# A change to a kernel

A Trainium2 kernel in raw Bass. Each change is traced through the code before it is run; then its result is given, and at the end why.

## The inputs

From the reference program:

~~~python
kernel_name = 'mk_conv_preact_d2_conv_nchw512_r4_e65bf3'
~~~

The reference program's inputs, by name, type and shape:

~~~text
x: float32 [32, 128, 56, 56]
L0_conv_w_offset: float32 [3, 1, 3]
L0_conv_w_deform: float32 [1, 1, 3]
L0_conv_b_deform: float32 [1]
L1_conv_k1_w: float32 [64, 128]
L1_conv_k1_b: float32 [64]
L1_conv_k1_g: float32 [64]
L1_conv_k1_be: float32 [64]
L1_conv_k1_m: float32 [64]
L1_conv_k1_v: float32 [64]
L1_conv_k2_w: float32 [64, 64]
L1_conv_k2_b: float32 [64]
L1_conv_k2_g: float32 [64]
L1_conv_k2_be: float32 [64]
L1_conv_k2_m: float32 [64]
L1_conv_k2_v: float32 [64]
L1_conv_q1_w: float32 [64, 128]
L1_conv_q1_b: float32 [64]
L1_conv_q1_g: float32 [64]
L1_conv_q1_be: float32 [64]
L1_conv_q1_m: float32 [64]
L1_conv_q1_v: float32 [64]
L1_conv_q2_w: float32 [64, 64]
L1_conv_q2_b: float32 [64]
L1_conv_q2_g: float32 [64]
L1_conv_q2_be: float32 [64]
L1_conv_q2_m: float32 [64]
L1_conv_q2_v: float32 [64]
L1_conv_v_w: float32 [64, 128]
L1_conv_v_b: float32 [64]
L1_conv_w_w: float32 [128, 64]
L1_conv_w_b: float32 [128]
~~~

## The kernel

This version passes the check below. Parts that the changes do not touch are left out, as marked.

~~~python
from contextlib import ExitStack
import concourse.bass as bass
from concourse import mybir
F32 = mybir.dt.float32
F32R = mybir.dt.float32r
I32 = mybir.dt.int32
ALU = mybir.AluOpType
ACT = mybir.ActivationFunctionType
P = 128
NIMG = 32
PAIR = 2
ROUNDS = (NIMG - 4) // PAIR
H = W = 56
HALO = 4
HD = 64
UROWS = 8
UNITS = H // UROWS
UPIX = UROWS * W
PROWS = H + 2 * HALO
PCOLS = W + 2 * HALO
SW = 7
STRIPS = W // SW
WIN = SW + 2 * HALO
CROWS = 8
CHUNKS = PROWS // CROWS
CPIX = CROWS * PCOLS
CKEYS = CROWS * WIN
VCOLS = HD + 1
TILES = 4 * STRIPS
TPG = 4
GROUPS = TILES // TPG
MAXQ = 16 * SW
GN = 4
EPS = 1e-5
NEG = -1e30
LN3 = 1.0986122886681098
TAPS = 3
def tile(k):
    band, strip = divmod(k, STRIPS)
    rows = min(16, H - 16 * band)
    return band, strip, rows, rows * SW
def window_chunks(k):
    band, _, rows, _ = tile(k)
    return range(2 * band, 2 * band + (rows + 2 * HALO) // CROWS)
Y_SLOT = [-20, -16, -12, -8, -4, 0, 5]
BAND_UNITS = [3, 5, 7, 7]
BAND_CHUNKS = [3, 5, 7, 8]
CH = dict(stats=13, aggr=20, c1=21, d1=22, c2=23, d3=24, p3=25, c3=26, d4=27, a4=28, p4=29, d6=31,
          a6=32, d7=33, p7=34, c4=35, d9=36, c5=37, d11=38, p11=39)
N_DG, N_PG, N_CG, N_AG = 12, 37, 5, 4
class Image:
    def __init__(self, offset, register=None):
        self.offset, self.register = offset, register
    def __add__(self, n):
        return Image(self.offset + n, self.register)
    def exists(self):
        return self.register is not None or 0 <= self.offset < NIMG
    def parity(self):
        return self.offset % 2
    def index(self):
        return self.offset if self.register is None else self.register * PAIR + self.offset
class Event:
    def __init__(self, sem, per, step=1):
        self.sem, self.per, self.step = sem, per, step
        self.before, self.here = 0, 0
    def next(self, n=1):
        self.here += n
        return self.sem
    def count(self, m, k):
        return max(0, m.offset // self.step * self.per + k - self.before)
    def end_part(self, rounds):
        self.before += self.here * rounds
        self.here = 0
def lagged(n, t, lag):
    return (n, t - lag) if t >= lag else (n + -1, t - lag + TILES)
def slots(first, last, drain=0, register=None):
    for o in range(first, last + 1):
        for t in range(TILES):
            yield Image(o, register), t
    for t in range(drain):
        yield Image(last + 1, register), t
def build(nc, x, par, w1, w2, wv, wo, bo, bv, wg, out):
    x_d = x.rearrange("n c p -> n c p")
    with ExitStack() as ctx:
        def sb(name, shape, dt=F32):
            return ctx.enter_context(nc.sbuf_tensor(name, shape, dt))
        def sem(name):
            return ctx.enter_context(nc.semaphore(name))
        ident = sb("ident", [P, P])
        ones = sb("ones", [P, P])
        group_avg = sb("group_avg", [P, P])
        band = sb("band", [P, TAPS, P])
        conv = sb("conv", [P, TAPS, P])
# ... lines 94 to 96 left out
        base_f = sb("base_f", [P, TAPS])
# ... lines 98 to 114 left out
        wvT = sb("wvT", [P, HD])
        woT = sb("woT", [P, 2, P])
        raw = sb("raw", [P, 2, H * W])
        x1 = sb("x1", [P, H, W])
        yp = sb("yp", [P, CHUNKS * CPIX])
        hid = sb("hid", [P, UROWS, W])
        tq = sb("tq", [P, UROWS, W])
        tk = sb("tk", [P, UPIX])
        qq = sb("qq", [P, TILES, MAXQ], F32R)
        kh = sb("kh", [P, CHUNKS * CPIX], F32R)
# ... lines 125 to 134 left out
        stats = sb("stats", [P, UNITS, 6])
        st = sb("st", [P, 2])
        g1 = sb("g1", [P, 48])
        hats = sb("hats", [P, TAPS, 2, P])
        hat_sum = sb("hat_sum", [P, P])
        diag = sb("diag", [P, P])
        junk = sb("junk", [P, P])
        ps_s = [ctx.enter_context(nc.psum_tensor(f"ps_s{i}", [P, 3, CKEYS], F32)) for i in range(2)]
        ps_t = [ctx.enter_context(nc.psum_tensor(f"ps_t{i}", [P, 512], F32)) for i in range(2)]
        ps_c = ctx.enter_context(nc.psum_tensor("ps_c", [P, 512], F32))
        ps_g = ctx.enter_context(nc.psum_tensor("ps_g", [P, 512], F32))
        ps_p = ctx.enter_context(nc.psum_tensor("ps_p", [P, 512], F32))
        ps_q = ctx.enter_context(nc.psum_tensor("ps_q", [P, 512], F32))
        def inside(buf, u, parts=slice(0, P)):
            a = buf[parts, CPIX * u:CPIX * u + 1]
            return bass.AP(a.tensor, a.offset + CROWS * HALO + HALO,
                           [list(a.ap[0]), [CPIX - HALO, 2], [1, HALO], [CROWS, W]])
        def halves(a):
            return a.rearrange("p (h r c) -> p h r c", h=2, c=W)
        def window(buf, c, strip, parts=slice(0, P)):
            return buf[parts, CPIX * c + CROWS * SW * strip:CPIX * c + CROWS * SW * strip + CKEYS]
        in_par, in_w = sem("in_par"), sem("in_w")
# ... lines 157 to 162 left out
        N_ID = 2
        N_BAND = N_ID + 1 + 3 + 4
        with nc.Block() as block:
            @block.sync
            def _(sp):
                sp.dma_start(par_s[:], par.rearrange("p (a b) -> p a b", a=3)).then_inc(in_par, 16)
                sp.dma_start(wg_s[:], wg.partition_broadcast(P)).then_inc(in_par, 16)
                for s, d in ((w1_s, w1), (w2_s, w2), (wv_s, wv), (wo_s, wo), (bo_s, bo), (bv_s, bv)):
                    sp.dma_start(s[:], d).then_inc(in_w, 16)
# ... lines 172 to 174 left out
                def done(instruction):
                    n[0] += 1
                    instruction.then_inc(g_const, 1)
                    gp.wait_ge(g_const, n[0])
# ... lines 179 to 195 left out
                def bn(instruction):
                    k[0] += 1
                    instruction.then_inc(g_bn, 1)
                    gp.wait_ge(g_bn, k[0])
# ... lines 200 to 277 left out
        def event(name, per, step=1):
            events.append(Event(sem(name), per, step))
            return events[-1]
# ... lines 281 to 296 left out
        h_ps = event("h_ps", UNITS)
        h_done = event("h_done", UNITS)
        q_ps = event("q_ps", UNITS)
        qh_done = event("qh_done", UNITS)
        k_ps = event("k_ps", UNITS)
        kh_done = event("kh_done", UNITS)
        ql_done = event("ql_done", UNITS)
        kl_done = event("kl_done", UNITS)
        v_ps = event("v_ps", CHUNKS)
        v_done = event("v_done", CHUNKS)
        bs_done = event("bs_done", UNITS)
        dg, pg, cg, ag = event("dg", N_DG), event("pg", N_PG), event("cg", N_CG), event("ag", N_AG)
        def units_at(n, t):
            for m, rel in ((n, t), (n + 1, t - TILES)):
                if m.exists():
                    for u, at in reversed(list(enumerate(Y_SLOT))):
                        if -1 <= rel - at <= 6:
                            yield m, u, rel - at
        def chain_at(n, t):
            for m, rel in ((n + 2, t), (n + 1, t + TILES)):
                if m.exists():
                    yield m, rel
        def query_tiles(u):
            b, half = divmod(u, 2)
            part = qq[:, STRIPS * b:STRIPS * (b + 1), UROWS * SW * half:UROWS * SW * (half + 1)]
            return part.rearrange("p s (r c) -> p r s c", c=SW)
        D, SQ, VE, R, T0, PL, POS, ZS, EX, GATE, RG, A_, M1, AV, D1, SQ1, VE1, R1, B_, YA, YB, M1G = (
            0, 1, 2, 3, 4, 5, 6, 9, 10, 11, 12, 13, 14, 15, 16, 17, 18, 19, 20, 21, 22, 23)
        X_A, X_B, Y_A, Y_B = 24, 26, 28, 30
        def col(c, n=1):
            return g1[:, c:c + n]
        def images(first, last, drain=0, register=None):
            with nc.Block() as block:
                @block.sync
                def _(sp):
                    def store(m, b):
                        rows = min(16, H - 16 * b)
                        sp.wait_ge(o_done.sem, o_done.count(m, 2 * b + 2))
                        sp.dma_start(out[m.index(), :, 16 * b * W:(16 * b + rows) * W],
                                     ost[:, b % 2, 0:rows, :].rearrange("p a b -> p (a b)")).then_inc(stored[b % 2].next(16), 16)
                    def slot(n, t):
                        if t == 5 and (n + -1).exists():
                            store(n + -1, 3)
                        m = n + 2
                        if t == 7 and m.exists():
                            if n.exists():
                                sp.wait_ge(x1_done.sem, x1_done.count(n, UNITS))
                                sp.wait_ge(y_done.sem, y_done.count(n, UNITS))
                            sp.dma_start(raw[:, m.parity(), :], x_d[m.index(), :, :]).then_inc(x_in[m.parity()].next(16), 16)
                        if t in (13, 21, 29) and n.exists():
                            store(n, (t - 13) // 8)
# ... lines 348 to 352 left out
                def _(pe):
                    def scores(n, t):
                        b, s, rows, _ = tile(t)
                        if t % STRIPS == 0:
                            pe.wait_ge(ql_done.sem, ql_done.count(n, BAND_UNITS[b]))
                            pe.wait_ge(kl_done.sem, kl_done.count(n, BAND_UNITS[b]))
                        pe.wait_ge(z_done.sem, z_done.count(n, t - 1))
                        chunks = window_chunks(t)
                        o = ps_s[t % 2][0:MAXQ, 0:len(chunks), :]
                        def keys(buf):
                            return buf[:].rearrange("p (c k) -> p c k", k=CPIX)[
                                :, chunks.start:chunks.stop, CROWS * SW * s:CROWS * SW * s + CKEYS]
                        nc.tensor.matmul(o, qq[:, t, :], keys(kh), start=True, stop=False)
                        nc.tensor.matmul(o, qq[0:HD, t, :], keys(kl), start=False,
                                         stop=True).then_inc(s_done.next(), 1)
                    def transposed(n, t):
                        _, _, rows, nq = tile(t)
                        pe.wait_ge(e_done.sem, e_done.count(n, t + 1))
                        pe.wait_ge(eT_done.sem, eT_done.count(n, t - 1))
                        for i in range(len(window_chunks(t))):
                            last = nc.tensor.transpose(ps_t[t % 2][0:CKEYS, i * nq:(i + 1) * nq],
                                                       e[0:nq, t % 2, i * CKEYS:(i + 1) * CKEYS], ident[0:nq, 0:nq])
                        last.then_inc(t_done.next(), 1)
# ... lines 376 to 388 left out
                    def context_transposed(n, g):
                        nq = tile(g * TPG)[3]
                        pe.wait_ge(cx_done.sem, cx_done.count(n, g + 1))
                        pe.wait_ge(o_done.sem, o_done.count(n, g))
                        for h in range(2):
                            last = nc.tensor.transpose(ps_g[:, h * nq:(h + 1) * nq],
                                                       cx[0:nq, 2 * h:2 * h + 2, :].rearrange("p a b -> p (a b)"),
                                                       ident[0:nq, 0:nq])
                        last.then_inc(cT_ps.next(), 1)
                    def output(n, g):
                        nq = tile(g * TPG)[3]
                        pe.wait_ge(cT_done.sem, cT_done.count(n, g + 1))
                        o = ps_g[:, 0:4 * nq].rearrange("p (h a q) -> p h a q", h=2, a=2)
                        for a in range(2):
                            last = nc.tensor.matmul(o[:, :, a, :], woT[:, a, :], cT[:, :, 0:nq], start=True, stop=True)
                        last.then_inc(o_ps.next(), 1)
                    def hidden(m, u):
                        pe.wait_ge(y_done.sem, y_done.count(m, u + 1))
                        pe.wait_ge(v_done.sem, v_done.count(m, u))
                        nc.tensor.matmul(ps_p[:, 0:UPIX], w1T[:], inside(yp, u), start=True,
                                         stop=True).then_inc(h_ps.next(), 1)
                    def query(m, u):
                        pe.wait_ge(h_done.sem, h_done.count(m, u + 1))
                        nc.tensor.matmul(ps_p[:, 0:UPIX], w2T[0:HD, :], hid[0:HD, :, :], start=True,
                                         stop=True).then_inc(q_ps.next(), 1)
                    def key(m, u):
                        pe.wait_ge(qh_done.sem, qh_done.count(m, u + 1))
                        nc.tensor.matmul(ps_p[:, 0:UPIX], w2T[HD:P, :], hid[HD:P, :, :], start=True,
                                         stop=True).then_inc(k_ps.next(), 1)
                    def values(m, c):
                        pe.wait_ge(y_done.sem, y_done.count(m, min(c + 1, UNITS)))
                        if c < UNITS:
                            pe.wait_ge(kh_done.sem, kh_done.count(m, c + 1))
                        else:
                            pe.wait_ge(v_done.sem, v_done.count(m, c))
                        for s in range(STRIPS):
                            last = nc.tensor.matmul(ps_p[0:CKEYS, s * HD:(s + 1) * HD], window(yp, c, s), wvT[:],
                                                    start=True, stop=True)
                        last.then_inc(v_ps.next(), 1)
                    def chain(m, at):
                        def avg(k, src, ready, to):
                            pe.wait_ge(dg.sem, dg.count(m, ready))
                            nc.tensor.matmul(ps_q[:, to:to + 1], group_avg[:], src, start=True,
                                             stop=True).then_inc(cg.next(), 1)
                        if at == CH["c1"]:
                            avg(1, st[:, 0:1], 1, 0)
                        if at == CH["c2"]:
                            avg(2, col(SQ), 3, 1)
                        if at == CH["c3"]:
                            pe.wait_ge(pg.sem, pg.count(m, 7))
                            for k in range(TAPS):
                                nc.tensor.matmul(ps_q[:, 4 + k:5 + k], conv[:, k, :], col(PL), start=True, stop=True)
                            nc.tensor.matmul(ps_q[:, P:2 * P], ones[:], diag[:], start=True, stop=True).then_inc(cg.next(), 1)
                        if at == CH["c4"]:
                            pe.wait_ge(pg.sem, pg.count(m, 20))
                            nc.tensor.matmul(ps_q[:, 2:3], group_avg[:], col(M1), start=True, stop=True).then_inc(cg.next(), 1)
                        if at == CH["c5"]:
                            avg(5, col(SQ1), 11, 3)
                    def slot(n, t):
                        if n.exists():
                            scores(n, t)
                        for lag, work in ((1, transposed), (2, context)):
                            m, k = lagged(n, t, lag)
                            if m.exists():
                                work(m, k)
                        m, k = lagged(n, t, 6)
                        if k % TPG == 0 and m.exists():
                            context_transposed(m, k // TPG)
                        m, k = lagged(n, t, 8)
                        if k % TPG == 0 and m.exists():
                            output(m, k // TPG)
                        for m, u, since in units_at(n, t):
                            if since == 1:
                                hidden(m, u)
                            if since == 2:
                                query(m, u)
                            if since == 3:
                                key(m, u)
                            if since == 4:
                                values(m, u)
                            if since == 5 and u == UNITS - 1:
                                values(m, u + 1)
                        for m, at in chain_at(n, t):
                            chain(m, at)
# ... lines 473 to 475 left out
                def _(act):
                    def exponentials(n, t):
                        _, _, rows, nq = tile(t)
                        keys = (rows + CROWS) * WIN
                        act.wait_ge(z_done.sem, z_done.count(n, t + 1))
                        act.wait_ge(t_done.sem, t_done.count(n, t - 1))
                        nc.scalar.activation(e[0:nq, t % 2, 0:keys], z[0:nq, t % 2, 0:keys], ACT.Exp,
                                             bias=zmin[0:nq, t % 2:t % 2 + 1], scale=-1.0).then_inc(e_done.next(), 1)
                    def copy(n, t):
                        _, _, _, nq = tile(t)
                        cols = nq * len(window_chunks(t))
                        act.wait_ge(t_done.sem, t_done.count(n, t + 1))
                        act.wait_ge(c_done.sem, c_done.count(n, t - 1))
                        nc.scalar.activation(eT[:, t % 2, 0:cols], ps_t[t % 2][0:CKEYS, 0:cols],
                                             ACT.Copy).then_inc(eT_done.next(), 1)
                    def relu(to, src, column):
                        return nc.scalar.activation(to, src, ACT.Relu, bias=bn_t[:, column:column + 1])
                    def slot(n, t):
                        if n.exists():
                            exponentials(n, t)
                        m, k = lagged(n, t, 1)
                        if m.exists():
                            copy(m, k)
                        for m, u, since in units_at(n, t):
                            flat = ps_p[:, 0:UPIX]
                            if since == 1:
                                act.wait_ge(h_ps.sem, h_ps.count(m, u + 1))
                                act.wait_ge(k_ps.sem, k_ps.count(m, u))
                                relu(hid[:].rearrange("p a b -> p (a b)"), flat, 0).then_inc(h_done.next(), 1)
                            if since == 2:
                                act.wait_ge(q_ps.sem, q_ps.count(m, u + 1))
                                act.wait_ge(ql_done.sem, ql_done.count(m, u))
                                relu(tq[:].rearrange("p a b -> p (a b)"), flat, 1)
                                relu(query_tiles(u), flat.rearrange("p (r s c) -> p r s c", s=STRIPS, c=SW), 1
                                     ).then_inc(qh_done.next(), 1)
                            if since == 3:
                                act.wait_ge(k_ps.sem, k_ps.count(m, u + 1))
                                act.wait_ge(kl_done.sem, kl_done.count(m, u))
                                relu(tk[:], flat, 2)
                                relu(inside(kh, u), halves(flat), 2).then_inc(kh_done.next(), 1)
                        for m, at in chain_at(n, t):
                            if at == CH["a4"]:
                                act.wait_ge(dg.sem, dg.count(m, 6))
                                act.wait_ge(pg.sem, pg.count((m + -1), 13))
                                for k in range(TAPS):
                                    nc.scalar.activation(hats[:, k, 0, :], iota_f[:], ACT.Abs, bias=col(POS + k),
                                                         scale=-1.0).then_inc(ag.next(), 1)
                            if at == CH["a6"]:
                                act.wait_ge(dg.sem, dg.count(m, 7))
                                nc.scalar.activation(col(EX), col(ZS), ACT.Exp, bias=nbd[:, 0:1],
                                                     scale=-1.0).then_inc(ag.next(), 1)
                    for n, t in slots(first, last, drain, register):
                        slot(n, t)
                @block.gpsimd
                def _(gp):
                    def chain(m, at):
                        def steps(first, *instructions):
                            for i, make in enumerate(instructions):
                                gp.wait_ge(pg.sem, pg.count(m, first + i))
                                make().then_inc(pg.next(), 1)
                        def rsqrt(to, ve, t):
                            return (lambda: gp.tensor_tensor(to, ve, mhalf[:, 0:1], ALU.pow),
                                    lambda: gp.tensor_tensor(t, to, to, ALU.mult),
                                    lambda: gp.tensor_tensor(t, t, ve, ALU.mult),
                                    lambda: gp.tensor_scalar(t, t, -0.5, 1.5, ALU.mult, ALU.add),
                                    lambda: gp.tensor_tensor(to, to, t, ALU.mult))
                        if at == CH["p3"]:
                            gp.wait_ge(dg.sem, dg.count(m, 4))
                            steps(0, *rsqrt(col(R), col(VE), col(T0)),
                                  lambda: gp.tensor_tensor(col(PL), col(D), col(R), ALU.mult),
                                  lambda: gp.tensor_scalar(diag[:], ident[:], col(PL), None, ALU.mult))
                        if at == CH["p4"]:
                            gp.wait_ge(ag.sem, ag.count(m, 3))
                            def tap(k):
                                far, hat = hats[:, k, 0, :], hats[:, k, 1, :]
                                return (lambda: gp.tensor_scalar(hat, far, -1.0, 1.0, ALU.mult, ALU.add),
                                        lambda: gp.tensor_scalar(hat, hat, 0.0, wg_s[:, 9 + k:10 + k], ALU.max, ALU.mult))
                            steps(7, *tap(0), *tap(1), *tap(2),
                                  lambda: gp.tensor_tensor(hat_sum[:], hats[:, 0, 1, :], hats[:, 1, 1, :], ALU.add),
                                  lambda: gp.tensor_tensor(hat_sum[:], hat_sum[:], hats[:, 2, 1, :], ALU.add))
                        if at == CH["p7"]:
                            gp.wait_ge(dg.sem, dg.count(m, 9))
                            steps(15,
                                  lambda: gp.tensor_tensor(col(RG), col(R), col(GATE), ALU.mult),
                                  lambda: gp.tensor_scalar(col(A_), col(RG), 1.0, None, ALU.add),
                                  lambda: gp.tensor_tensor(col(T0), col(RG), col(D), ALU.mult),
                                  lambda: gp.tensor_tensor(col(AV), col(A_), col(A_), ALU.mult),
                                  lambda: gp.tensor_tensor(col(M1), col(T0), st[:, 0:1], ALU.add),
                                  lambda: gp.tensor_tensor(col(AV), col(AV), st[:, 1:2], ALU.mult),
                                  lambda: gp.tensor_tensor(col(M1G), st[:, 0:1], col(D), ALU.subtract),
                                  lambda: gp.tensor_tensor(col(M1G), col(M1G), col(RG), ALU.mult))
                        if at == CH["p11"]:
                            gp.wait_ge(dg.sem, dg.count(m, 12))
                            gp.wait_ge(y_done.sem, y_done.count(m + -1, 0))
                            gp.wait_ge(x1_done.sem, x1_done.count(m + -1, 0))
                            steps(23, *rsqrt(col(R1), col(VE1), col(T0)),
                                  lambda: gp.tensor_tensor(col(YA), col(A_), col(R1), ALU.mult),
                                  lambda: gp.tensor_tensor(col(T0), col(D1), col(M1), ALU.subtract),
                                  lambda: gp.tensor_tensor(col(T0), col(T0), col(M1G), ALU.subtract),
                                  lambda: gp.tensor_tensor(col(YB), col(T0), col(R1), ALU.mult),
                                  lambda: gp.tensor_tensor(col(B_), bo_s[:], col(M1G), ALU.subtract),
                                  lambda: gp.tensor_scalar(col(X_A + m.parity()), col(A_), 1.0, None, ALU.mult),
                                  lambda: gp.tensor_scalar(col(X_B + m.parity()), col(B_), 1.0, None, ALU.mult),
                                  lambda: gp.tensor_scalar(col(Y_A + m.parity()), col(YA), 1.0, None, ALU.mult),
                                  lambda: gp.tensor_scalar(col(Y_B + m.parity()), col(YB), 1.0, None, ALU.mult))
                    def normed(m, u):
                        if u == 0:
                            gp.wait_ge(pg.sem, pg.count(m, N_PG))
                        gp.wait_ge(v_ps.sem, v_ps.count(m + -1, u + 2))
                        gp.tensor_scalar(inside(yp, u), halves(raw[:, m.parity(), UPIX * u:UPIX * (u + 1)]),
                                         col(Y_A + m.parity()), col(Y_B + m.parity()),
                                         ALU.mult, ALU.add).then_inc(y_done.next(), 1)
                    def residual(m, u):
                        gp.wait_ge(o_done.sem, o_done.count(m + -1, 2 * (u // 2) + 2))
                        gp.tensor_scalar(x1[:, UROWS * u:UROWS * (u + 1), :].rearrange("p a b -> p (a b)"),
                                         raw[:, m.parity(), UPIX * u:UPIX * (u + 1)],
                                         col(X_A + m.parity()), col(X_B + m.parity()),
                                         ALU.mult, ALU.add).then_inc(x1_done.next(), 1)
                    def slot(n, t):
                        for m, u, since in units_at(n, t):
                            if since == -1:
                                normed(m, u)
                            if since == 2:
                                residual(m, u)
                            if since == 4:
                                gp.wait_ge(kh_done.sem, kh_done.count(m, u + 1))
                                gp.tensor_tensor(inside(kl, u, slice(0, HD)), halves(tk[0:HD, :]),
                                                 inside(kh, u, slice(0, HD)).bitcast(F32),
                                                 ALU.subtract).then_inc(kl_done.next(), 1)
                                gp.wait_ge(kl_done.sem, kl_done.count(m, u + 1))
                        for m, at in chain_at(n, t):
                            chain(m, at)
# ... lines 608 to 610 left out
                def _(dve):
                    def masked(n, t):
                        _, _, rows, nq = tile(t)
                        chunks = len(window_chunks(t))
                        dve.wait_ge(s_done.sem, s_done.count(n, t + 1))
                        dve.wait_ge(e_done.sem, e_done.count(n, t - 1))
                        nc.vector.tensor_tensor_reduce(
                            z[0:nq, t % 2, 0:chunks * CKEYS],
                            ps_s[t % 2][0:nq, 0:chunks, :].rearrange("p c k -> p (c k)"),
                            mask[0:nq, 0:chunks].rearrange("p c a b -> p (c a b)"), scale=-1.0, scalar=3e38,
                            op0=ALU.add, op1=ALU.min, accum_out=zmin[0:nq, t % 2:t % 2 + 1]).then_inc(z_done.next(), 1)
                    def normalised(n, g):
                        nq = tile(g * TPG)[3]
                        dve.wait_ge(c_done.sem, c_done.count(n, TPG * (g + 1)))
                        dve.wait_ge(cT_ps.sem, cT_ps.count(n, g))
                        c = ps_c[0:nq, 0:TPG * VCOLS].rearrange("p (a b) -> p a b", b=VCOLS)
                        nc.vector.reciprocal(rden[0:nq, :], c[:, :, HD]).then_inc(rd_done.next(), 1)
                        dve.wait_ge(rd_done.sem, rd_done.count(n, g + 1))
                        nc.vector.tensor_tensor(cx[0:nq, :, :], c[:, :, 0:HD],
                                                rden[0:nq, :].unsqueeze(2).to_broadcast([nq, TPG, HD]),
                                                ALU.mult).then_inc(cx_done.next(), 1)
                    def context_copy(n, g):
                        nq = tile(g * TPG)[3]
                        dve.wait_ge(cT_ps.sem, cT_ps.count(n, g + 1))
                        dve.wait_ge(o_ps.sem, o_ps.count(n, g))
                        nc.vector.tensor_copy(cT[:, :, 0:nq], ps_g[:, 0:2 * nq].rearrange("p (a b) -> p a b", a=2)
                                              ).then_inc(cT_done.next(), 1)
                    def final(n, g):
                        b, s, rows, nq = tile(g * TPG)
                        dve.wait_ge(o_ps.sem, o_ps.count(n, g + 1))
                        dve.wait_ge(stored[b % 2].sem, stored[b % 2].count(n, 16 * (b // 2)))
                        dve.wait_ge(x1_done.sem, x1_done.count(n, min(2 * b + 2, UNITS)))
                        def part(t):
                            return t[:, :, SW * s:SW * (s + TPG)].rearrange("p h (a w) -> p a h w", w=SW)
                        nc.vector.tensor_tensor(part(ost[:, b % 2, 0:rows, :]),
                                                ps_g[:, 0:TPG * nq].rearrange("p (a h w) -> p a h w", a=TPG, w=SW),
                                                part(x1[:, 16 * b:16 * b + rows, :]), ALU.add).then_inc(o_done.next(), 1)
                    def values_copy(m, c):
                        dve.wait_ge(v_ps.sem, v_ps.count(m, c + 1))
                        kind = 0 if c == 0 else 2 if c == CHUNKS - 1 else 1
                        nc.vector.tensor_tensor(v[:, c, :, 0:HD],
                                                ps_p[0:CKEYS, :].rearrange("p (a b) -> p a b", b=HD),
                                                vbias[0:CKEYS, kind, :, :], ALU.add).then_inc(v_done.next(), 1)
                    def chain(m, at):
                        def step(k, instruction):
                            instruction.then_inc(dg.next(), 1)
                            dve.wait_ge(dg.sem, dg.count(m, k))
                        i = at - CH["stats"]
                        if 0 <= i < UNITS:
                            if i == 0:
                                dve.wait_ge(x_in[m.parity()].sem, x_in[m.parity()].count(m, 16))
                                dve.wait_ge(dg.sem, dg.count(m, 0))
                            nc.vector.bn_stats(stats[:, i, :], raw[:, m.parity(), UPIX * i:UPIX * (i + 1)]
                                               ).then_inc(bs_done.next(), 1)
                        if at == CH["aggr"]:
                            dve.wait_ge(bs_done.sem, bs_done.count(m, UNITS))
                            step(1, nc.vector.bn_aggr(st[:], stats[:].rearrange("p a b -> p (a b)")))
                        if at == CH["d1"]:
                            dve.wait_ge(cg.sem, cg.count(m, 1))
                            step(2, nc.vector.tensor_tensor(col(D), st[:, 0:1], ps_q[:, 0:1], ALU.subtract))
                            step(3, nc.vector.scalar_tensor_tensor(col(SQ), col(D), col(D), st[:, 1:2],
                                                                   ALU.mult, ALU.add))
                        if at == CH["d3"]:
                            dve.wait_ge(cg.sem, cg.count(m, 2))
                            step(4, nc.vector.tensor_scalar(col(VE), ps_q[:, 1:2], EPS, None, ALU.add))
                        if at == CH["d4"]:
                            dve.wait_ge(cg.sem, cg.count(m, 3))
                            step(5, nc.vector.tensor_tensor(col(POS, 3), ps_q[:, 4:7], base_f[:], ALU.add))
                            step(6, nc.vector.tensor_scalar(col(POS, 3), col(POS, 3), 0.0, P - 1.0, ALU.max, ALU.min))
                        if at == CH["d6"]:
                            dve.wait_ge(pg.sem, pg.count(m, 15))
                            step(7, nc.vector.scalar_tensor_tensor(junk[:], ps_q[:, P:2 * P], 1.0, hat_sum[:],
                                                                   ALU.mult, ALU.mult, accum_out=col(ZS)))
                        if at == CH["d7"]:
                            dve.wait_ge(ag.sem, ag.count(m, 4))
                            step(8, nc.vector.tensor_scalar(col(EX), col(EX), 1.0, None, ALU.add))
                            step(9, nc.vector.reciprocal(col(GATE), col(EX)))
                        if at == CH["d9"]:
                            dve.wait_ge(cg.sem, cg.count(m, 4))
                            step(10, nc.vector.tensor_tensor(col(D1), col(M1), ps_q[:, 2:3], ALU.subtract))
                            dve.wait_ge(pg.sem, pg.count(m, 23))
                            step(11, nc.vector.scalar_tensor_tensor(col(SQ1), col(D1), col(D1), col(AV),
                                                                    ALU.mult, ALU.add))
                        if at == CH["d11"]:
                            dve.wait_ge(cg.sem, cg.count(m, 5))
                            step(12, nc.vector.tensor_scalar(col(VE1), ps_q[:, 3:4], EPS, None, ALU.add))
                    def slot(n, t):
                        if n.exists():
                            masked(n, t)
                        m, k = lagged(n, t, 7)
                        if k % TPG == 0 and m.exists():
                            context_copy(m, k // TPG)
                        m, k = lagged(n, t, 9)
                        if k % TPG == 0 and m.exists():
                            final(m, k // TPG)
                        for m, u, since in units_at(n, t):
                            if since == 3:
                                dve.wait_ge(qh_done.sem, qh_done.count(m, u + 1))
                                tiles = query_tiles(u)[HD:P]
                                nc.vector.tensor_tensor(tiles, tq[HD:P].rearrange("p r (s c) -> p r s c", c=SW),
                                                        tiles.bitcast(F32), ALU.subtract).then_inc(ql_done.next(), 1)
                            if since == 5:
                                values_copy(m, u)
                            if since == 6 and u == UNITS - 1:
                                values_copy(m, u + 1)
                        for m, at in chain_at(n, t):
                            chain(m, at)
                        m, k = lagged(n, t, 5)
                        if k % TPG == 0 and m.exists():
                            normalised(m, k // TPG)
                    for n, t in slots(first, last, drain, register):
                        slot(n, t)
        def restart(rounds=1):
            for e in events:
                e.end_part(rounds)
            with nc.Block() as block:
                @block.gpsimd
                def _(gp):
                    gp.sem_clear(range(events[0].sem.num, events[-1].sem.num + 1))
# ... lines 730 to 735 left out
def kernel(**inputs):
# ... lines 737 to 742 left out
    def stacked(top, bottom, layer):
        return _np.stack([_np.concatenate([a[f"{top}{layer}_{p}"], a[f"{bottom}{layer}_{p}"]])
                          for p in ("b", "g", "be", "m", "v")], axis=1)
# ... lines 746 to 759 left out
    args = [nc.dram_tensor(k, t.shape, _mybir.dt.from_np(t.dtype), kind="ExternalInput").ap()
            for k, t in arrays.items()]
    args.append(nc.dram_tensor("out_0_dram", (NIMG, P, H * W), _mybir.dt.float32, kind="ExternalOutput").ap())
# ... lines 763 to 766 left out
~~~

## The check

Each version is built for the chip and then run in the instruction-level simulator with its race detector on. The run must end, and the outputs must be finite and agree with the reference within bounds. A version can fail by a data race, a semaphore race, a deadlock, NaN or inf, wrong values, a read of memory that it has not written, or a refusal by the build. The simulator fills memory that was never written with NaN and refuses most reads of bytes that still belong to an earlier tile. The race detector takes semaphore waits and drains, with what follows from them, as order. Queue order serves between TensorE's matmuls and transposes, except in the row-tile case below; on another engine it does not order a compute instruction's write after an earlier compute instruction's read, whatever the distance. It also counts as data races, when nothing orders them, two engines on one PSUM bank and 32-partition quadrant, reads included; two matmuls from different row tiles of one tiling mode into one bank and quadrant; and two Pool instructions in which different Q7 cores both read or both write the same 16 partitions, the cores being counted from each operand's start partition. A wait on an engine's compute instruction covers its earlier compute instructions. Most reads of SBUF or PSUM bytes last written under another tensor's name are refused, padding included.

## Change 1, to the kernel above

~~~diff
--- before.py
+++ after.py
@@ -43,11 +43,13 @@
     band, _, rows, _ = tile(k)
     return range(2 * band, 2 * band + (rows + 2 * HALO) // CROWS)
 Y_SLOT = [-20, -16, -12, -8, -4, 0, 5]
+V_SLOT = [at + 4 for at in Y_SLOT] + [10]
+CHAIN_READS = ((2, "d1"), (4, "d3"), (7, "d4"), (11, "d9"), (13, "d11"))
 BAND_UNITS = [3, 5, 7, 7]
 BAND_CHUNKS = [3, 5, 7, 8]
-CH = dict(stats=13, aggr=20, c1=21, d1=22, c2=23, d3=24, p3=25, c3=26, d4=27, a4=28, p4=29, d6=31,
-          a6=32, d7=33, p7=34, c4=35, d9=36, c5=37, d11=38, p11=39)
-N_DG, N_PG, N_CG, N_AG = 12, 37, 5, 4
+CH = dict(stats=12, aggr=19, c1=22, d1=23, c2=26, d3=27, p3=28, c3=30, d4=31, a4=32, p4=33, d6=35,
+          a6=36, d7=37, p7=37, c4=38, d9=39, c5=40, d11=41, p11=41)
+N_DG, N_PG, N_CG, N_AG = 13, 37, 5, 4
 class Image:
     def __init__(self, offset, register=None):
         self.offset, self.register = offset, register
@@ -118,7 +120,7 @@
         x1 = sb("x1", [P, H, W])
         yp = sb("yp", [P, CHUNKS * CPIX])
         hid = sb("hid", [P, UROWS, W])
-        tq = sb("tq", [P, UROWS, W])
+        tq = sb("tq", [P, UPIX])
         tk = sb("tk", [P, UPIX])
         qq = sb("qq", [P, TILES, MAXQ], F32R)
         kh = sb("kh", [P, CHUNKS * CPIX], F32R)
@@ -138,13 +140,14 @@
         hats = sb("hats", [P, TAPS, 2, P])
         hat_sum = sb("hat_sum", [P, P])
         diag = sb("diag", [P, P])
+        pooled_row = sb("pooled_row", [P, P])
         junk = sb("junk", [P, P])
         ps_s = [ctx.enter_context(nc.psum_tensor(f"ps_s{i}", [P, 3, CKEYS], F32)) for i in range(2)]
         ps_t = [ctx.enter_context(nc.psum_tensor(f"ps_t{i}", [P, 512], F32)) for i in range(2)]
         ps_c = ctx.enter_context(nc.psum_tensor("ps_c", [P, 512], F32))
         ps_g = ctx.enter_context(nc.psum_tensor("ps_g", [P, 512], F32))
         ps_p = ctx.enter_context(nc.psum_tensor("ps_p", [P, 512], F32))
-        ps_q = ctx.enter_context(nc.psum_tensor("ps_q", [P, 512], F32))
+        ps_v = ctx.enter_context(nc.psum_tensor("ps_v", [P, 512], F32))
         def inside(buf, u, parts=slice(0, P)):
             a = buf[parts, CPIX * u:CPIX * u + 1]
             return bass.AP(a.tensor, a.offset + CROWS * HALO + HALO,
@@ -297,10 +300,12 @@
         h_ps = event("h_ps", UNITS)
         h_done = event("h_done", UNITS)
         q_ps = event("q_ps", UNITS)
+        tq_done = event("tq_done", UNITS)
+        k_ps = event("k_ps", UNITS)
+        tk_done = event("tk_done", UNITS)
         qh_done = event("qh_done", UNITS)
-        k_ps = event("k_ps", UNITS)
+        ql_done = event("ql_done", UNITS)
         kh_done = event("kh_done", UNITS)
-        ql_done = event("ql_done", UNITS)
         kl_done = event("kl_done", UNITS)
         v_ps = event("v_ps", CHUNKS)
         v_done = event("v_done", CHUNKS)
@@ -309,7 +314,7 @@
         def units_at(n, t):
             for m, rel in ((n, t), (n + 1, t - TILES)):
                 if m.exists():
-                    for u, at in reversed(list(enumerate(Y_SLOT))):
+                    for u, at in enumerate(Y_SLOT):
                         if -1 <= rel - at <= 6:
                             yield m, u, rel - at
         def chain_at(n, t):
@@ -404,7 +409,7 @@
                         last.then_inc(o_ps.next(), 1)
                     def hidden(m, u):
                         pe.wait_ge(y_done.sem, y_done.count(m, u + 1))
-                        pe.wait_ge(v_done.sem, v_done.count(m, u))
+                        pe.wait_ge(tk_done.sem, tk_done.count(m, u))
                         nc.tensor.matmul(ps_p[:, 0:UPIX], w1T[:], inside(yp, u), start=True,
                                          stop=True).then_inc(h_ps.next(), 1)
                     def query(m, u):
@@ -412,23 +417,26 @@
                         nc.tensor.matmul(ps_p[:, 0:UPIX], w2T[0:HD, :], hid[0:HD, :, :], start=True,
                                          stop=True).then_inc(q_ps.next(), 1)
                     def key(m, u):
-                        pe.wait_ge(qh_done.sem, qh_done.count(m, u + 1))
+                        pe.wait_ge(tq_done.sem, tq_done.count(m, u + 1))
                         nc.tensor.matmul(ps_p[:, 0:UPIX], w2T[HD:P, :], hid[HD:P, :, :], start=True,
                                          stop=True).then_inc(k_ps.next(), 1)
                     def values(m, c):
                         pe.wait_ge(y_done.sem, y_done.count(m, min(c + 1, UNITS)))
-                        if c < UNITS:
-                            pe.wait_ge(kh_done.sem, kh_done.count(m, c + 1))
-                        else:
-                            pe.wait_ge(v_done.sem, v_done.count(m, c))
+                        pe.wait_ge(v_done.sem, v_done.count(m, c))
+                        if (m + 1).exists():
+                            reads = [k for k, at in CHAIN_READS if CH[at] <= V_SLOT[c] + TILES]
+                            pe.wait_ge(dg.sem, dg.count(m + 1, max(reads, default=0)))
                         for s in range(STRIPS):
-                            last = nc.tensor.matmul(ps_p[0:CKEYS, s * HD:(s + 1) * HD], window(yp, c, s), wvT[:],
+                            last = nc.tensor.matmul(ps_v[0:CKEYS, s * HD:(s + 1) * HD], window(yp, c, s), wvT[:],
                                                     start=True, stop=True)
                         last.then_inc(v_ps.next(), 1)
                     def chain(m, at):
+                        if at in (CH["c1"], CH["c2"], CH["c3"], CH["c4"], CH["c5"]):
+                            chunks = sum(v_at < at - TILES for v_at in V_SLOT)
+                            pe.wait_ge(v_done.sem, v_done.count(m + -1, chunks))
                         def avg(k, src, ready, to):
                             pe.wait_ge(dg.sem, dg.count(m, ready))
-                            nc.tensor.matmul(ps_q[:, to:to + 1], group_avg[:], src, start=True,
+                            nc.tensor.matmul(ps_v[:, to:to + 1], group_avg[:], src, start=True,
                                              stop=True).then_inc(cg.next(), 1)
                         if at == CH["c1"]:
                             avg(1, st[:, 0:1], 1, 0)
@@ -437,13 +445,13 @@
                         if at == CH["c3"]:
                             pe.wait_ge(pg.sem, pg.count(m, 7))
                             for k in range(TAPS):
-                                nc.tensor.matmul(ps_q[:, 4 + k:5 + k], conv[:, k, :], col(PL), start=True, stop=True)
-                            nc.tensor.matmul(ps_q[:, P:2 * P], ones[:], diag[:], start=True, stop=True).then_inc(cg.next(), 1)
+                                nc.tensor.matmul(ps_v[:, 4 + k:5 + k], conv[:, k, :], col(PL), start=True, stop=True)
+                            nc.tensor.matmul(ps_v[:, 8:8 + P], ones[:], diag[:], start=True, stop=True).then_inc(cg.next(), 1)
                         if at == CH["c4"]:
                             pe.wait_ge(pg.sem, pg.count(m, 20))
-                            nc.tensor.matmul(ps_q[:, 2:3], group_avg[:], col(M1), start=True, stop=True).then_inc(cg.next(), 1)
+                            nc.tensor.matmul(ps_v[:, 2:3], group_avg[:], col(M1), start=True, stop=True).then_inc(cg.next(), 1)
                         if at == CH["c5"]:
-                            avg(5, col(SQ1), 11, 3)
+                            avg(5, col(SQ1), 12, 3)
                     def slot(n, t):
                         if n.exists():
                             scores(n, t)
@@ -505,14 +513,11 @@
                             if since == 2:
                                 act.wait_ge(q_ps.sem, q_ps.count(m, u + 1))
                                 act.wait_ge(ql_done.sem, ql_done.count(m, u))
-                                relu(tq[:].rearrange("p a b -> p (a b)"), flat, 1)
-                                relu(query_tiles(u), flat.rearrange("p (r s c) -> p r s c", s=STRIPS, c=SW), 1
-                                     ).then_inc(qh_done.next(), 1)
+                                relu(tq[:], flat, 1).then_inc(tq_done.next(), 1)
                             if since == 3:
                                 act.wait_ge(k_ps.sem, k_ps.count(m, u + 1))
                                 act.wait_ge(kl_done.sem, kl_done.count(m, u))
-                                relu(tk[:], flat, 2)
-                                relu(inside(kh, u), halves(flat), 2).then_inc(kh_done.next(), 1)
+                                relu(tk[:], flat, 2).then_inc(tk_done.next(), 1)
                         for m, at in chain_at(n, t):
                             if at == CH["a4"]:
                                 act.wait_ge(dg.sem, dg.count(m, 6))
@@ -521,7 +526,7 @@
                                     nc.scalar.activation(hats[:, k, 0, :], iota_f[:], ACT.Abs, bias=col(POS + k),
                                                          scale=-1.0).then_inc(ag.next(), 1)
                             if at == CH["a6"]:
-                                act.wait_ge(dg.sem, dg.count(m, 7))
+                                act.wait_ge(dg.sem, dg.count(m, 8))
                                 nc.scalar.activation(col(EX), col(ZS), ACT.Exp, bias=nbd[:, 0:1],
                                                      scale=-1.0).then_inc(ag.next(), 1)
                     for n, t in slots(first, last, drain, register):
@@ -554,7 +559,7 @@
                                   lambda: gp.tensor_tensor(hat_sum[:], hats[:, 0, 1, :], hats[:, 1, 1, :], ALU.add),
                                   lambda: gp.tensor_tensor(hat_sum[:], hat_sum[:], hats[:, 2, 1, :], ALU.add))
                         if at == CH["p7"]:
-                            gp.wait_ge(dg.sem, dg.count(m, 9))
+                            gp.wait_ge(dg.sem, dg.count(m, 10))
                             steps(15,
                                   lambda: gp.tensor_tensor(col(RG), col(R), col(GATE), ALU.mult),
                                   lambda: gp.tensor_scalar(col(A_), col(RG), 1.0, None, ALU.add),
@@ -565,7 +570,7 @@
                                   lambda: gp.tensor_tensor(col(M1G), st[:, 0:1], col(D), ALU.subtract),
                                   lambda: gp.tensor_tensor(col(M1G), col(M1G), col(RG), ALU.mult))
                         if at == CH["p11"]:
-                            gp.wait_ge(dg.sem, dg.count(m, 12))
+                            gp.wait_ge(dg.sem, dg.count(m, 13))
                             gp.wait_ge(y_done.sem, y_done.count(m + -1, 0))
                             gp.wait_ge(x1_done.sem, x1_done.count(m + -1, 0))
                             steps(23, *rsqrt(col(R1), col(VE1), col(T0)),
@@ -597,7 +602,7 @@
                                 normed(m, u)
                             if since == 2:
                                 residual(m, u)
-                            if since == 4:
+                            if since == 5:
                                 gp.wait_ge(kh_done.sem, kh_done.count(m, u + 1))
                                 gp.tensor_tensor(inside(kl, u, slice(0, HD)), halves(tk[0:HD, :]),
                                                  inside(kh, u, slice(0, HD)).bitcast(F32),
@@ -649,7 +654,7 @@
                         dve.wait_ge(v_ps.sem, v_ps.count(m, c + 1))
                         kind = 0 if c == 0 else 2 if c == CHUNKS - 1 else 1
                         nc.vector.tensor_tensor(v[:, c, :, 0:HD],
-                                                ps_p[0:CKEYS, :].rearrange("p (a b) -> p a b", b=HD),
+                                                ps_v[0:CKEYS, :].rearrange("p (a b) -> p a b", b=HD),
                                                 vbias[0:CKEYS, kind, :, :], ALU.add).then_inc(v_done.next(), 1)
                     def chain(m, at):
                         def step(k, instruction):
@@ -667,33 +672,34 @@
                             step(1, nc.vector.bn_aggr(st[:], stats[:].rearrange("p a b -> p (a b)")))
                         if at == CH["d1"]:
                             dve.wait_ge(cg.sem, cg.count(m, 1))
-                            step(2, nc.vector.tensor_tensor(col(D), st[:, 0:1], ps_q[:, 0:1], ALU.subtract))
+                            step(2, nc.vector.tensor_tensor(col(D), st[:, 0:1], ps_v[:, 0:1], ALU.subtract))
                             step(3, nc.vector.scalar_tensor_tensor(col(SQ), col(D), col(D), st[:, 1:2],
                                                                    ALU.mult, ALU.add))
                         if at == CH["d3"]:
                             dve.wait_ge(cg.sem, cg.count(m, 2))
-                            step(4, nc.vector.tensor_scalar(col(VE), ps_q[:, 1:2], EPS, None, ALU.add))
+                            step(4, nc.vector.tensor_scalar(col(VE), ps_v[:, 1:2], EPS, None, ALU.add))
                         if at == CH["d4"]:
                             dve.wait_ge(cg.sem, cg.count(m, 3))
-                            step(5, nc.vector.tensor_tensor(col(POS, 3), ps_q[:, 4:7], base_f[:], ALU.add))
+                            step(5, nc.vector.tensor_tensor(col(POS, 3), ps_v[:, 4:7], base_f[:], ALU.add))
                             step(6, nc.vector.tensor_scalar(col(POS, 3), col(POS, 3), 0.0, P - 1.0, ALU.max, ALU.min))
+                            step(7, nc.vector.tensor_copy(pooled_row[:], ps_v[:, 8:8 + P]))
                         if at == CH["d6"]:
                             dve.wait_ge(pg.sem, pg.count(m, 15))
-                            step(7, nc.vector.scalar_tensor_tensor(junk[:], ps_q[:, P:2 * P], 1.0, hat_sum[:],
+                            step(8, nc.vector.scalar_tensor_tensor(junk[:], pooled_row[:], 1.0, hat_sum[:],
                                                                    ALU.mult, ALU.mult, accum_out=col(ZS)))
                         if at == CH["d7"]:
                             dve.wait_ge(ag.sem, ag.count(m, 4))
-                            step(8, nc.vector.tensor_scalar(col(EX), col(EX), 1.0, None, ALU.add))
-                            step(9, nc.vector.reciprocal(col(GATE), col(EX)))
+                            step(9, nc.vector.tensor_scalar(col(EX), col(EX), 1.0, None, ALU.add))
+                            step(10, nc.vector.reciprocal(col(GATE), col(EX)))
                         if at == CH["d9"]:
                             dve.wait_ge(cg.sem, cg.count(m, 4))
-                            step(10, nc.vector.tensor_tensor(col(D1), col(M1), ps_q[:, 2:3], ALU.subtract))
+                            step(11, nc.vector.tensor_tensor(col(D1), col(M1), ps_v[:, 2:3], ALU.subtract))
                             dve.wait_ge(pg.sem, pg.count(m, 23))
-                            step(11, nc.vector.scalar_tensor_tensor(col(SQ1), col(D1), col(D1), col(AV),
+                            step(12, nc.vector.scalar_tensor_tensor(col(SQ1), col(D1), col(D1), col(AV),
                                                                     ALU.mult, ALU.add))
                         if at == CH["d11"]:
                             dve.wait_ge(cg.sem, cg.count(m, 5))
-                            step(12, nc.vector.tensor_scalar(col(VE1), ps_q[:, 3:4], EPS, None, ALU.add))
+                            step(13, nc.vector.tensor_scalar(col(VE1), ps_v[:, 3:4], EPS, None, ALU.add))
                     def slot(n, t):
                         if n.exists():
                             masked(n, t)
@@ -705,10 +711,16 @@
                             final(m, k // TPG)
                         for m, u, since in units_at(n, t):
                             if since == 3:
+                                dve.wait_ge(tq_done.sem, tq_done.count(m, u + 1))
+                                tiles = query_tiles(u)
+                                src = tq[:].rearrange("p (r s c) -> p r s c", s=STRIPS, c=SW)
+                                nc.vector.tensor_copy(tiles, src).then_inc(qh_done.next(), 1)
                                 dve.wait_ge(qh_done.sem, qh_done.count(m, u + 1))
-                                tiles = query_tiles(u)[HD:P]
-                                nc.vector.tensor_tensor(tiles, tq[HD:P].rearrange("p r (s c) -> p r s c", c=SW),
-                                                        tiles.bitcast(F32), ALU.subtract).then_inc(ql_done.next(), 1)
+                                nc.vector.tensor_tensor(tiles[HD:P], src[HD:P], tiles[HD:P].bitcast(F32),
+                                                        ALU.subtract).then_inc(ql_done.next(), 1)
+                            if since == 4:
+                                dve.wait_ge(tk_done.sem, tk_done.count(m, u + 1))
+                                nc.vector.tensor_copy(inside(kh, u), halves(tk[:])).then_inc(kh_done.next(), 1)
                             if since == 5:
                                 values_copy(m, u)
                             if since == 6 and u == UNITS - 1:
~~~

### Trace

1. Hunks in order.
 - `V_SLOT`, `CHAIN_READS` are new; `CH` is respaced; `N_DG` goes 12 to 13.
 - `tq` becomes flat; SBUF `pooled_row` is added; PSUM `ps_q` becomes `ps_v`.
 - Events `tq_done`, `tk_done` are added; `units_at` goes in ascending order.
 - PE: `hidden` waits `tk_done`; `key` waits `tq_done`; `values` writes `ps_v` and waits `v_done`, `dg`; `chain` writes `ps_v` after `v_done`.
 - ACT: one relu each into `tq`, `tk`; dg numbers move.
 - Pool: dg numbers move; the `kl` subtract moves from since 4 to 5.
 - DVE: `values_copy` and the chain read `ps_v`; step 7 copies the row out; DVE now writes `qq` and `kh`.

2. Slot geometry. STRIPS = 8, TILES = 32. `V_SLOT` = [-16,-12,-8,-4,0,4,9,10], in the image's own slots. The last matches `since == 5` for u=6 (5+5). Chain step `at` of image m+1 falls at at-32 in image m's slots: c1 -10, d1 -9, c2 -6, d3 -5, c3 -2, d4 -1, c4 6, d9 7, c5 8, d11 9.

3. Can a chain matmul overwrite values that DVE has not copied? `chunks = sum(v_at < at - TILES ...)` gives 2, 3, 4, 6, 6 for c1 to c5. No chain slot equals a value slot, so these are exactly the chunks issued before each. Copies come at -15,-11,-7,-3,1,5,10,11. The `v_done.count(m + -1, chunks)` wait closes it; being cumulative, it covers older images.

4. Can `values` overwrite a chain result unread? Chunk at -8: limit 24, d1=23, waits dg 2, the read of column 0. At -4: limit 28, dg 4. At 0: limit 32, dg 7, after both step 5 and the row copy. At 4: limit 36, dg 7. At 9: limit 41, `<=` admits d11=41, dg 13. At 10: dg 13. Chunks 0 and 1 have limits 16 and 20, no reads, count 0, which still means all steps of the previous image. For image 31 `(m + 1).exists()` is false and no chain follows. Closed by these waits.

5. Chain against chain on the bank: c2 waits dg 3; c3 waits pg 7, whose Pool block waited dg 4; c4 waits pg 20, behind dg 10; c5 waits dg 12, past read 11. The next c1 waits dg 1 of its image. No PE write meets a DVE read.

6. In `images`, `ps_p` now has only PE and ACT. `hidden` waits `tk_done.count(m, u)`, the previous key's read; `query` waits `h_done`; `key` waits `tq_done`. That also separates the lower and upper row-tile matmuls. `hid` is rewritten after `k_ps.count(m, u)`.

7. `tq`: ACT rewrites it after `ql_done.count(m, u)`. DVE copies, waits `qh_done`, subtracts, then increments `ql_done`, covering both reads. `tk`: rewritten after `kl_done.count(m, u)`; the Pool subtract waited `kh_done`, so the DVE copy's read is covered too.

8. Are `kh` and `qq` overwritten under scores? The kh copy of unit u is at Y+4 and touches chunks u, u+1. u0: slot 16 of the previous image, where band 0 ended at tile 7. u3: slot 28, chunks 3, 4, band 1 ended at 15. u4: slot 0, chunks 4, 5, band 2 ended at 23. u6: slot 9, chunks 6, 7, previous band 3 finished. `tk_done` comes after `k_ps`, which covers earlier PE reads. `qq` u0 is written at slot 15, tiles 0 to 7, behind `q_ps`; u6 at slot 8, tiles 24 to 31. Both are ordered.

9. Are they ready for scores? The `ql_done` wait covers the copy on DVE, and `kl_done` covers `kh_done`. Band 0 needs 3 units: kl of u2 at slot -7. Band 1 needs 5: u4 at 1, before tile 8. Band 2 needs 7: u6 at 10, before 16. Good.

10. `kl` WAR: Pool waits `kh_done`, signalled after DVE waits on `tk_done`, itself after `k_ps`. The old kl chunks have the same window as kh, so their readers are covered.

11. Deadlock through same-slot waits. p7 and d7 are both at 37: d7 needs ag 4 from slot 36, and DVE needs nothing of Pool later in that slot. p11 and d11 are both at 41: d11 needs cg 5 from slot 40. PE's chunk 6 at slot 9 waits dg 13 of DVE slot 9, which needs `s_done` (PE issued scores earlier in that slot), `o_ps` from slot 8, and `tk_done` from ACT slot 8. No cycle. Then pg 37 is complete at slot 9 and `normed(m,0)` comes at slot 11. Chain c3 30 needs pg 7 from 28; a4 32 needs dg 6 from 31; p4 33, d6 35, a6 36 follow in order.

12. Ascending `units_at`: units are spaced 4 or 5. Pairs are since 3/-1, 4/0, 5/1, 6/2. ACT meets only one of 1, 2, 3. ACT's since 3 needs kl of the previous unit, at that unit's since 5, two or three slots earlier. PE and DVE pairs share no awaited result inside a slot. At slot 11 the old image's chunk 7 copy meets the new `normed(m,0)`, which needs only `v_ps` 2 of the old image.

13. Renumbering: steps 1 to 13 are contiguous; a4 keeps 6, a6 takes 8 (ZS), p7 takes 10 (GATE), p11 takes 13 (VE1), c5 takes 12 (SQ1). `N_DG` = 13 agrees. `pooled_row` is written whole at step 7 and read at 8 after the step wait; its next write follows that wait. `st` is rewritten at 19, after d9's pg 23 wait covered Pool's reads.

14. `yp`: `values` drops `kh_done`, but its read needs only `y_done`, kept. `normed` waits `v_ps.count(m - 1, u + 2)`; PE's hidden read of that unit was issued before those values.

15. Legality. The copies have three free dims on each side: r,s,c into `query_tiles`, and 2x4x56 into `inside`. The subtract's inputs both start at partition 64. DVE already wrote F32R tiles by the old subtract, and the residual is taken from the written bytes. `ps_v` is one 2 KiB bank, columns 8 to 135 fit; eight strips of 64 fill all 512 columns of 120 partitions before `values_copy`. PSUM stays at 8 banks; SBUF grows 512 bytes, small.

16. Parts and restart: the new events come from `event`, so the clear range takes them, and `end_part` counts them. The calls of `images` and the context code are left out (partly), so they are not judged.

17. Weighing: no fault followed. The riskiest new access is the shared `ps_v` bank, above all chunk 6 at slot 9 beside d11; `CH[at] <= V_SLOT[c] + TILES` makes it wait for dg 13, and the chain's `v_done` wait closes the other side. A remaining risk is F32R rounding in the DVE copy, which the subtraction should absorb. The forecast is a pass.

Verdict before the run: it passes the check (chance of passing: 85 in 100).

### Result

The version passed the check.

## Why change 1 passed

A near version deadlocked:

~~~text
DeadlockException: Deadlock detected!
simulate(): machine quiescent with 41 timeline(s) still parked — deadlock:
  core 0 I-6091: parked on SemWait { wait: SyncWait { sync_type: semaphore, id: 123, ant_name: Some("o_done"), wait_mode: sem_ge_imm, wait_value: Some(8), wait_reg: None }, receive_overhead_ns: 0 }
  core 0 I-6596: parked on SemWait { wait: SyncWait { sync_type: semaphore, id: 139, ant_name: Some("dg"), wait_mode: sem_ge_imm, wait_value: Some(8), wait_reg: None }, receive_overhead_ns: 29 }
[cut]
~~~

From that version to this one:

~~~diff
--- before.py
+++ after.py
@@ -424,6 +424,7 @@
                         pe.wait_ge(y_done.sem, y_done.count(m, min(c + 1, UNITS)))
                         pe.wait_ge(v_done.sem, v_done.count(m, c))
-                        reads = [k for k, at in CHAIN_READS if CH[at] <= V_SLOT[c] + TILES]
-                        pe.wait_ge(dg.sem, dg.count(m + 1, max(reads, default=0)))
+                        if (m + 1).exists():
+                            reads = [k for k, at in CHAIN_READS if CH[at] <= V_SLOT[c] + TILES]
+                            pe.wait_ge(dg.sem, dg.count(m + 1, max(reads, default=0)))
                         for s in range(STRIPS):
                             last = nc.tensor.matmul(ps_v[0:CKEYS, s * HD:(s + 1) * HD], window(yp, c, s), wvT[:],
~~~

The riskiest place is the shared bank `ps_v`: `values` fills all 512 columns for image m, while the chain of m+1 keeps results in columns 0 to 6 and 8 to 135 for DVE. Two waits keep them apart. The chain waits `v_done.count(m + -1, chunks)`, and `values` waits for the last chain read due by its slot, taken from `CHAIN_READS`: 0, 0, 2, 4, 7, 7, 13, 13 for the eight chunks.

From chunk 2 on, that second wait is satisfiable only if the next image has a chain. `chain_at` yields only existing images, so image 32 never increments `dg`. The near version lacked `if (m + 1).exists():` and waited for it anyway.

The message fits, if the last part starts at image 30 (the calls are left out). Then 7 of image 31's 13 steps came earlier, 6 remain, and chunk 2 of image 31, in slot 24 of image 30, waits for 6 + 2 = 8: the printed `dg` value. PE stops there. The parked `o_done` 8 fits band 2's store of image 30, whose last group comes at slot 29. The message does not name these instructions, so this pairing is likely. The rule comes from the code and the message: a wait for a count that no instruction supplies never ends.

On a chip. No chip run of this version is shown, and a pass in the simulator leaves that open.

The trace in hindsight. The forecast was right. Step 4 decided it, with its counts and "For image 31 `(m + 1).exists()` is false"; step 3 closed the other side.

Step 3 is false in "No chain slot equals a value slot": d11 falls at 9, as does chunk 6; the PE steps c1 to c5 share none. Step 8 is false in "chunks 3, 4, band 1 ended at 15": band 2 also reads chunk 4, up to tile 23, still before slot 28. Step 12's list "3/-1, 4/0, 5/1, 6/2" is incomplete: the spacing of 5 gives 4/-1, 5/0, 6/1. Its "spaced 4 or 5" holds only within an image: unit 6 and the next image's unit 0 are 7 apart, which gives the 6/-1 pair that the step itself meets at slot 11.

Step 16's claims about `event`, `end_part` and the clear range rest on printed lines; it left the calls of `images` and the context code unjudged. The pass settles for the simulator the doubt over F32R rounding in step 17.

To carry over. When a pipelined kernel gains a wait on the next image's progress, check the last image: if that next image never runs, the wait needs the same existence guard as the work that would increment it.
